# Gated cross-attention and gated FP8 feed-forward, each after layer normalisation

A Trainium2 kernel in raw Bass, and a series of changes to it. Each change is traced through the code, then its result is given.

The kernel walks one Python list, `order`, whose steps the tensor, scalar and vector engines unroll in the same sequence: context, token and exponential transposes ("C", "X", "T", "N"), high parts of the context rows ("R"), scores ("S"), masking and maximum ("M"), exponentials ("E"), weighted sums ("V", "A"), the second layer normalisation ("L"), weight rounding ("W") and the feed-forward steps ("H", "Y"). Transposes pass through a ring of three PSUM banks; for all but "N", ScalarE copies out a high part, VectorE subtracts it to form a low part, and three matmul products per term recover the precision of the scores. GpSimd computes the reciprocal square roots, the mask bias, the low parts of the context rows and the weight rounding, while the sync and scalar queues issue the loads. There is no automatic ordering: counting semaphores such as `filled`, `hi_ready`, `freed`, `var_ready` and `exp_ready` order every hand-over between engines, and `link` orders dependent operations on one engine.

## The reference

~~~python
import numpy as np
import jax
import jax.numpy as jnp
def _softmax(x, axis=-1):
    return jax.nn.softmax(x, axis=axis)
def _gelu(x):
    return jax.nn.gelu(x, approximate=True)
def _silu(x):
    return jax.nn.silu(x)
def _sigmoid(x):
    return jax.nn.sigmoid(x)
def _layernorm(x, axis=-1, eps=1e-05):
    m = jnp.mean(x, axis=axis, keepdims=True)
    v = jnp.var(x, axis=axis, keepdims=True)
    return (x - m) / jnp.sqrt(v + eps)
def _scatter_add(tgt, idx, src, axis=0):
    return tgt.at[idx].add(src)
def _segment_sum(src, seg, n):
    return jax.ops.segment_sum(src, seg, n)
kernel_name = 'mk_flamingo_gated_d1_seqx_r8_045ed4'
def setup_inputs(seed: int=0):
    np.random.seed(seed)
    _w = jnp.asarray
    def _rec_inputs():
        import jax
        import jax.numpy as jnp
        _rk = jax.random.key(seed)
        x = -0.000125 + 0.9999 * jax.random.normal(jax.random.fold_in(_rk, 1), (4, 256, 256), jnp.float32)
        _lenS = 256 - jax.random.randint(jax.random.fold_in(_rk, 7), (4,), 0, max(1, 256 // 4) + 1, jnp.int32)
        _lenS2 = 1601 - jax.random.randint(jax.random.fold_in(_rk, 8), (4,), 0, max(1, 1601 // 4) + 1, jnp.int32)
        _ctx_2048P = jax.random.normal(jax.random.fold_in(_rk, 11), (4, 16, 256), jnp.float32)
        _ctx_2048c = jax.random.dirichlet(jax.random.fold_in(_rk, 511), 0.3 * jnp.ones((16,), jnp.float32), (4, 1601))
        _ctx_2048t = jnp.einsum('bsk,bkd->bsd', _ctx_2048c, _ctx_2048P)
        _ctx_2048t = _ctx_2048t * jax.lax.rsqrt(jnp.mean(jnp.square(_ctx_2048t)) + 1e-12) * 0.953939
        ctx_2048 = -0.000514642 + 1.00011 * (_ctx_2048t + 0.3 * jax.random.normal(jax.random.fold_in(_rk, 611), (4, 1601, 256), jnp.float32))
        _validS = jnp.arange(256)[None, :] < _lenS[:, None]
        _validS2 = jnp.arange(1601)[None, :] < _lenS2[:, None]
        _causal = jnp.tril(jnp.ones((256, 256), dtype=bool))
        mask_BxS2_bk0 = jnp.logical_not(jnp.broadcast_to(_validS2[:, :], (4, 1601)))
        _g = jax.random.normal(jax.random.fold_in(_rk, 9001), (2, 1), jnp.float32)
        _g = jnp.sign(_g) * jnp.maximum(jnp.abs(_g), 1.0) + (_g == 0) * 1.0
        g_xattn = _g[0]
        g_ffn = _g[1]
        return (x, ctx_2048, mask_BxS2_bk0, g_xattn, g_ffn)
    x, ctx_2048, mask_BxS2_bk0, g_xattn, g_ffn = _rec_inputs()
    def _L0_xattn_setup():
        import jax, jax.numpy as jnp
        import numpy as np
        key = jax.random.key(seed)
        k1, k2, k3 = jax.random.split(key, 3)
        B, S, D, M = (8, 256, 256, 128)
        hidden_states = jax.random.normal(k1, (B, S, D), dtype=jnp.float32)
        memory_tokens = jax.random.normal(k2, (B, M, D), dtype=jnp.float32)
        memory_mask = jax.random.randint(k3, (B, M), 0, 2).astype(jnp.bool_)
        return {'hidden_states': hidden_states, 'memory_tokens': memory_tokens, 'memory_mask': memory_mask}
    _L0_xattn_all = _L0_xattn_setup()
    _L0_xattn_in = {k: v for k, v in _L0_xattn_all.items() if k in ()}
    del _L0_xattn_all
    def _L0_ffn_setup():
        import jax, jax.numpy as jnp
        import numpy as np
        BF16 = jnp.bfloat16
        E4M3 = jnp.float8_e4m3fn
        FEATURES = 256
        HIDDEN = 1024
        B, S = (4, 256)
        def _qdot(x, w, out_dtype=BF16):
            return jnp.dot(x.astype(E4M3), w.astype(E4M3), preferred_element_type=out_dtype)
        key = jax.random.key(seed)
        k1, k2, k3 = jax.random.split(key, 3)
        x = jax.random.normal(k1, (B, S, FEATURES), dtype=BF16)
        w_gating = jax.random.normal(k2, (2, FEATURES, HIDDEN), dtype=jnp.float32) / np.sqrt(FEATURES)
        w_linear = jax.random.normal(k3, (HIDDEN, FEATURES), dtype=jnp.float32) / np.sqrt(HIDDEN)
        return {'x': x, 'w_gating': w_gating, 'w_linear': w_linear}
    _L0_ffn_all = _L0_ffn_setup()
    _L0_ffn_in = {k: v for k, v in _L0_ffn_all.items() if k in ('w_gating', 'w_linear')}
    del _L0_ffn_all
    return {'x': x, 'ctx_2048': ctx_2048, 'mask_BxS2_bk0': mask_BxS2_bk0, 'g_xattn': g_xattn, 'g_ffn': g_ffn, 'L0_ffn_w_gating': _L0_ffn_in['w_gating'], 'L0_ffn_w_linear': _L0_ffn_in['w_linear']}
def reference(x, ctx_2048, mask_BxS2_bk0, g_xattn, g_ffn, L0_ffn_w_gating, L0_ffn_w_linear):
    import jax
    import jax.numpy as jnp
    def _L0_xattn_ref(hidden_states, memory_tokens, memory_mask):
        import jax, jax.numpy as jnp
        import numpy as np
        B, S, D = hidden_states.shape
        scale = 1.0 / jnp.sqrt(jnp.asarray(D, hidden_states.dtype))
        scores = jnp.einsum('bsd,bmd->bsm', hidden_states, memory_tokens) * scale
        neg_inf = jnp.asarray(-1e+30, scores.dtype)
        scores = jnp.where(memory_mask[:, None, :], scores, neg_inf)
        attn = jax.nn.softmax(scores, axis=-1)
        readout = jnp.einsum('bsm,bmd->bsd', attn, memory_tokens)
        valid_b = jnp.any(memory_mask, axis=-1)
        out = jnp.where(valid_b[:, None, None], readout, jnp.zeros_like(readout))
        return out
    def _L0_ffn_ref(x, w_gating, w_linear):
        import jax, jax.numpy as jnp
        import numpy as np
        BF16 = jnp.bfloat16
        E4M3 = jnp.float8_e4m3fn
        FEATURES = 256
        HIDDEN = 1024
        B, S = (4, 256)
        def _qdot(x, w, out_dtype=BF16):
            return jnp.dot(x.astype(E4M3), w.astype(E4M3), preferred_element_type=out_dtype)
        ff_gate = _qdot(x, w_gating[0])
        gate_value = jax.nn.gelu(ff_gate)
        ff1 = _qdot(x, w_gating[1])
        activations = gate_value * ff1
        outputs = _qdot(activations, w_linear)
        return outputs
    x = x + jnp.tanh(g_xattn[0]) * _L0_xattn_ref(_layernorm(x, axis=-1), ctx_2048, mask_BxS2_bk0)
    x = x + jnp.tanh(g_ffn[0]) * _L0_ffn_ref(_layernorm(x, axis=-1), L0_ffn_w_gating, L0_ffn_w_linear)
    return x
_drawn_inputs = setup_inputs
def setup_inputs(seed=0):
    import zlib
    import numpy as np
    out = dict(_drawn_inputs(seed))
    spreads = {}
    factors = {}
    for name, (base, spread) in spreads.items():
        noise = np.random.default_rng([zlib.crc32(name.encode()), seed]).standard_normal(out[name].shape)
        drawn = base * np.exp(spread * noise) if base else spread * noise
        out[name] = jnp.asarray(drawn.astype(out[name].dtype))
    for name, factor in factors.items():
        out[name] = (out[name] * factor).astype(out[name].dtype)
    return out
~~~

## The kernel

This version passes the check below.

~~~python
import concourse.bass as bass
from concourse import mybir
from contextlib import ExitStack
def gated_cross_attention_ffn(
    nc: bass.Bass,
    x: bass.AP,
    ctx_2048: bass.AP,
    mask_BxS2_bk0: bass.AP,
    g_xattn: bass.AP,
    g_ffn: bass.AP,
    w_gating: bass.AP,
    w_linear: bass.AP,
    out: bass.AP,
):
    f32, f32r = mybir.dt.float32, mybir.dt.float32r
    bf16, f8 = mybir.dt.bfloat16, mybir.dt.float8e4
    u8, u16 = mybir.dt.uint8, mybir.dt.uint16
    ALU = mybir.AluOpType
    ACT = mybir.ActivationFunctionType
    B, S, D = x.shape
    K = ctx_2048.shape[1]
    HID = w_gating.shape[2]
    P = 128
    KD = D // P
    QT = S // P
    J = B * QT
    NF = K // P
    NT = NF + 1
    TAIL = K - NF * P
    TPAD = TAIL + TAIL % 2
    KPAD = NF * P + TPAD
    GT = 4
    NG = (NT + GT - 1) // GT
    BANK = 512
    CF = (NG - 1) * KD + 1
    HT = HID // P
    HALF = BANK
    NH = B * S // HALF
    WC = 6
    RING = 3
    EPS = 1e-5
    SCALE = float(D) ** -0.5
    NEG = 1e30
    x_v = x.rearrange("b (q p) d -> p (b q) d", p=P)
    out_v = out.rearrange("b (q p) d -> (b q) p d", p=P)
    def c_fills(b):
        return [("C", b, i) for i in range(CF)]
    order = c_fills(0)[:4] + [("X", 0)] + c_fills(0)[4:] + [("R", 0)]
    for b in range(B):
        j = QT * b
        order.append(("S", j))
        if b == 0:
            order += [("M", j)] + [("X", i) for i in range(1, B)] + [("E", j)]
        else:
            p = j - 1
            order += [("T", p, 0), ("T", p, 1), ("M", j), ("T", p, 2), ("V", p, 0), ("T", p, 3), ("E", j), ("V", p, 1),
                      ("V", p, 2), ("V", p, 3), ("A", p)]
        order += [("S", j + 1)]
        t = [("T", j, g) for g in range(NG)]
        if b + 1 < B:
            c = c_fills(b + 1)
            order += [c[0], c[1], t[0], c[2], t[1], ("V", j, 0), ("M", j + 1), c[3], t[2], ("V", j, 1), c[4], c[5], t[3],
                      ("V", j, 2)]
            order += [("L", b - 1), ("N", b - 1)] if b >= 1 else []
            order += [c[6], ("E", j + 1), ("R", b + 1), ("V", j, 3), ("A", j)]
        else:
            order += [t[0], t[1], ("M", j + 1), t[2], ("V", j, 0), t[3], ("E", j + 1), ("V", j, 1), ("L", b - 1),
                      ("V", j, 2), ("N", b - 1), ("V", j, 3), ("A", j)]
        order += [("W", i) for i in [[0, 1], [2, 3], [4, 5], []][b]]
    h = [("H", i) for i in range(NH * HT)]
    y = [("Y", i) for i in range(J)]
    p = J - 1
    order += [("T", p, 0), ("T", p, 1), ("T", p, 2), h[0], ("V", p, 0), ("T", p, 3), h[1], ("V", p, 1), h[2],
              ("V", p, 2), h[3], ("V", p, 3), ("A", p), h[4], h[5], h[6], ("L", B - 1), h[7], ("N", B - 1),
              h[8], h[9], y[0], h[10], h[11], y[1], h[12], h[13], y[2], h[14], h[15], y[3]] + y[4:]
    fills = [s for s in order if s[0] in "XCTN"]
    at = {f: i for i, f in enumerate(fills)}
    at_hi = {f: i for i, f in enumerate(f for f in fills if f[0] != "N")}
    with ExitStack() as stack:
        def sb(name, shape, dt):
            return stack.enter_context(nc.sbuf_tensor(name, shape, dt))
        def ps(name, shape, dt):
            return stack.enter_context(nc.psum_tensor(name, shape, dt))
        def sem(name):
            return stack.enter_context(nc.semaphore(name))
        cn = [sb(f"cn{i}", [P, NT, D], f32) for i in range(2)]
        chl = [sb(f"chl{i}", [P, NT, 2 * D], f32r) for i in range(2)]
        cT_hi = sb("cT_hi", [P, KD, KPAD], f32r)
        cT_lo = sb("cT_lo", [P, KD, KPAD], f32r)
        sp = sb("sp", [P, 2, KPAD], f32)
        pT_hi = sb("pT_hi", [P, NT, P], f32r)
        pT_lo = sb("pT_lo", [P, NT, P], f32r)
        mrow = sb("mrow", [P, 2, K], u8)
        bias = sb("bias", [P, 2, K], bf16)
        xs = sb("xs", [P, J, D], f32)
        xT_hi = sb("xT_hi", [P, J, KD, P], f32r)
        xT_lo = sb("xT_lo", [P, J, KD, P], f32r)
        xn2 = sb("xn2", [P, QT, D], f32)
        x2T = sb("x2T", [P, KD, B * S], f8)
        ws = sb("ws", [P, 2, HID], f32)
        wc = sb("wc", [P, 2, HID], bf16)
        wq = sb("wq", [P, WC, HID], bf16)
        act = sb("act", [P, NH, HT, HALF], f8)
        xn = act[:, :, :, :].rearrange("p a b c -> p (a b c)").bitcast(f32).rearrange("p (j d) -> p j d", j=J)
        gate = sb("gate", [P, 2, HALF], bf16)
        ident = sb("ident", [P, P], f32)
        half_pow = sb("half_pow", [P, J], f32)
        st = sb("st", [P, J, 6], f32)
        mv = sb("mv", [P, J, 2], f32)
        ve = sb("ve", [P, J], f32)
        rstd = sb("rstd", [P, J], f32)
        st2 = sb("st2", [P, J, 6], f32)
        mv2 = sb("mv2", [P, J, 2], f32)
        ve2 = sb("ve2", [P, J], f32)
        rstd2 = sb("rstd2", [P, J], f32)
        graw = sb("graw", [P, 2], f32)
        tg = sb("tg", [P, 2], f32)
        mx = sb("mx", [P, J], f32)
        nb = sb("nb", [P, J], f32)
        vt = sb("vt", [P, J], f32)
        rs = sb("rs", [P, J], f32)
        ri = sb("ri", [P, J], f32)
        fo = sb("fo", [P, J], f32)
        w1 = wq[:, 0:4, :].rearrange("p (g k) h -> p g k h", g=2)
        w2 = wq[:, 4:6, :].rearrange("p c (t d) -> p (c t) d", d=D)
        scores = ps("scores", [P, NG, BANK], f32)
        ring = [ps(f"ring{i}", [P, BANK], f32) for i in range(RING)]
        pv = ps("pv", [P, BANK], f32)
        ybank = ring + [pv]
        x_in = [sem("x_in0"), sem("x_in1")]
        g_in = sem("g_in")
        c_in = [[sem(f"c_in{i}{g}") for g in range(NG)] for i in range(2)]
        m_in = [sem("m_in0"), sem("m_in1")]
        w_in = [sem("w_in0"), sem("w_in1")]
        pad_zero = sem("pad_zero")
        ident_ready = sem("ident_ready")
        pool_link = sem("pool_link")
        dve_link = sem("dve_link")
        tg_ready = sem("tg_ready")
        var_ready = sem("var_ready")
        rstd_ready = sem("rstd_ready")
        xn_ready = sem("xn_ready")
        bias_ready = sem("bias_ready")
        c_hi = sem("c_hi")
        c_lo = sem("c_lo")
        filled = sem("filled")
        hi_ready = sem("hi_ready")
        freed = sem("freed")
        scored = sem("scored")
        masked = sem("masked")
        nb_ready = sem("nb_ready")
        exp_ready = sem("exp_ready")
        pv_done = sem("pv_done")
        pv_used = sem("pv_used")
        var2_ready = sem("var2_ready")
        rstd2_ready = sem("rstd2_ready")
        xn2_ready = sem("xn2_ready")
        wc_ready = sem("wc_ready")
        w_ready = sem("w_ready")
        h_full = sem("h_full")
        gate_ready = sem("gate_ready")
        act_ready = sem("act_ready")
        y_full = sem("y_full")
        y_added = sem("y_added")
        out_done = sem("out_done")
        def group(g):
            return (GT * g, min(GT * g + GT, NF), P) if g < NG - 1 else (NF, NT, TAIL)
        def split_out(f, hi):
            if f[0] == "X":
                t = xT_hi if hi else xT_lo
                return t[:, QT * f[1]:QT * (f[1] + 1), :, :].rearrange("p q k n -> p (q k n)"), (P, BANK)
            if f[0] == "T":
                t = pT_hi if hi else pT_lo
                t0, t1, parts = group(f[2])
                return t[0:parts, t0:t1, :].rearrange("p t n -> p (t n)"), (parts, (t1 - t0) * P)
            t = cT_hi if hi else cT_lo
            g, k = divmod(f[2], KD)
            if g < NG - 1:
                return t[:, k, BANK * g:BANK * (g + 1)], (P, BANK)
            return t[:, :, NF * P:KPAD], (P, KD * TPAD)
        def bank_view(f, size):
            v = ring[at[f] % RING][0:size[0], 0:size[1]]
            return v.rearrange("p (k n) -> p k n", k=KD) if f[0] == "C" and f[2] == CF - 1 else v
        block = stack.enter_context(nc.Block())
        @block.sync
        def _(sp_eng):
            def load_ctx(b):
                if b >= 2:
                    sp_eng.wait_ge(filled, at[("C", b - 2, CF - 1)] + 1)
                    sp_eng.wait_ge(c_lo, NG * (b - 1))
                rows = ctx_2048[b, 0:NF * P, :].rearrange("(p t) d -> p t d", t=NF)
                for g in range(NG - 1):
                    t0, t1, _ = group(g)
                    sp_eng.dma_start(cn[b % 2][:, t0:t1, :], rows[:, t0:t1, :]).then_inc(c_in[b % 2][g], 16)
                if b == 0:
                    sp_eng.wait_ge(pad_zero, 2)
                sp_eng.dma_start(cn[b % 2][0:TAIL, NF, :], ctx_2048[b, NF * P:K, :]).then_inc(c_in[b % 2][NG - 1], 16)
            def load_mask(b):
                if b >= 2:
                    sp_eng.wait_ge(bias_ready, b - 1)
                sp_eng.dma_start(mrow[:, b % 2, :], mask_BxS2_bk0[b:b + 1, :].broadcast_to([P, K])).then_inc(m_in[b % 2], 16)
            def load_w(i):
                if i >= 2:
                    sp_eng.wait_ge(w_ready, i - 1)
                if i < 4:
                    src = w_gating[i // KD, P * (i % KD):P * (i % KD + 1), :]
                    dst = ws[:, i % 2, :]
                else:
                    src = w_linear[(i - 4) * HID // 2:(i - 3) * HID // 2, :].rearrange("(t p) d -> p t d", p=P)
                    dst = ws[:, i % 2, :].rearrange("p (t d) -> p t d", d=D)
                sp_eng.dma_start(dst, src).then_inc(w_in[i % 2], 16)
            load_ctx(0)
            load_mask(0)
            load_ctx(1)
            load_mask(1)
            load_w(0)
            load_w(1)
            load_ctx(2)
            load_mask(2)
            load_w(2)
            load_w(3)
            load_ctx(3)
            load_mask(3)
            load_w(4)
            load_w(5)
            for j in range(J):
                sp_eng.wait_ge(y_added, j + 1)
                sp_eng.dma_start(out_v[j], xs[:, j, :]).then_inc(out_done, 16)
            sp_eng.wait_ge(out_done, 16 * J)
        @block.gpsimd
        def _(pool):
            links = [0]
            def link(ins):
                links[0] += 1
                ins.then_inc(pool_link, 1)
                pool.wait_ge(pool_link, links[0])
            def mask_bias(b):
                pool.wait_ge(m_in[b % 2], 16 * (b // 2 + 1))
                if b >= 2:
                    pool.wait_ge(masked, QT * (b - 1))
                nc.gpsimd.tensor_scalar(bias[:, b % 2, 0:NF * P].rearrange("p (t k) -> p t k", t=NF),
                                        mrow[:, b % 2, 0:NF * P].rearrange("p (k t) -> p t k", t=NF),
                                        NEG, -NEG, ALU.mult, ALU.add)
                nc.gpsimd.tensor_scalar(bias[:, b % 2, NF * P:K], mrow[:, b % 2, NF * P:K],
                                        NEG, -NEG, ALU.mult, ALU.add).then_inc(bias_ready, 1)
            def ctx_lo(b):
                for g in range(NG):
                    t0, t1, parts = group(g)
                    pool.wait_ge(c_hi, NG * b + g + 1)
                    if g == NG - 1:
                        pool.wait_ge(c_lo, NG * b + g)
                    nc.gpsimd.tensor_tensor(chl[b % 2][0:parts, t0:t1, D:2 * D], cn[b % 2][0:parts, t0:t1, :],
                                            chl[b % 2][0:parts, t0:t1, 0:D].bitcast(f32), ALU.subtract).then_inc(c_lo, 1)
                pool.wait_ge(c_lo, NG * (b + 1))
            def round_w(i):
                pool.wait_ge(wc_ready, i + 1)
                link(nc.gpsimd.tensor_tensor(ws[:, i % 2, :], ws[:, i % 2, :], wc[:, i % 2, :], ALU.add))
                nc.gpsimd.tensor_tensor(wq[:, i, :], ws[:, i % 2, :], wc[:, i % 2, :], ALU.subtract).then_inc(w_ready, 1)
            link(nc.gpsimd.memset(ident[:], 0.0))
            nc.gpsimd.affine_select(out=ident[:], in_=ident[:], compare_op=ALU.not_equal, fill=1.0, base=0,
                                    pattern=[[-1, P]], channel_multiplier=1).then_inc(ident_ready, 1)
            link(nc.gpsimd.memset(half_pow[:], -0.5))
            pool.wait_ge(var_ready, 1)
            nc.gpsimd.tensor_tensor(rstd[:, 0:QT], ve[:, 0:QT], half_pow[:, 0:QT], ALU.pow).then_inc(rstd_ready, 1)
            mask_bias(0)
            ctx_lo(0)
            pool.wait_ge(var_ready, 2)
            nc.gpsimd.tensor_tensor(rstd[:, QT:J], ve[:, QT:J], half_pow[:, QT:J], ALU.pow).then_inc(rstd_ready, 1)
            mask_bias(1)
            for b in range(B):
                if b >= 1:
                    pool.wait_ge(var2_ready, QT * b)
                    j = QT * (b - 1)
                    nc.gpsimd.tensor_tensor(rstd2[:, j:j + QT], ve2[:, j:j + QT], half_pow[:, 0:QT],
                                            ALU.pow).then_inc(rstd2_ready, 1)
                if b + 1 < B:
                    ctx_lo(b + 1)
                    if b + 2 < B:
                        mask_bias(b + 2)
                    round_w(QT * b)
                    round_w(QT * b + 1)
            pool.wait_ge(var2_ready, J)
            nc.gpsimd.tensor_tensor(rstd2[:, J - QT:J], ve2[:, J - QT:J], half_pow[:, 0:QT], ALU.pow).then_inc(rstd2_ready, 1)
        @block.scalar
        def _(actor):
            def fill_hi(f):
                actor.wait_ge(filled, at[f] + 1)
                dst, size = split_out(f, True)
                nc.scalar.activation(dst, bank_view(f, size), ACT.Copy).then_inc(hi_ready, 1)
            def ctx_hi(b):
                if b >= 2:
                    actor.wait_ge(pv_done, QT * (b - 1))
                for g in range(NG):
                    t0, t1, parts = group(g)
                    actor.wait_ge(c_in[b % 2][g], 16 * (b // 2 + 1))
                    nc.scalar.activation(chl[b % 2][0:parts, t0:t1, 0:D], cn[b % 2][0:parts, t0:t1, :],
                                         ACT.Copy).then_inc(c_hi, 1)
            def exp(j):
                actor.wait_ge(nb_ready, j + 1)
                nc.scalar.activation(sp[:, j % 2, 0:K], sp[:, j % 2, 0:K], ACT.Exp, bias=nb[:, j:j + 1],
                                     scale=SCALE, accum_out=rs[:, j:j + 1]).then_inc(exp_ready, 1)
            actor.dma_start(xs[:, 0:QT, :], x_v[:, 0:QT, :]).then_inc(x_in[0], 16)
            actor.dma_start(graw[:, 0:1], g_xattn.rearrange("(a b) -> a b", a=1).broadcast_to([P, 1])).then_inc(g_in, 16)
            actor.dma_start(graw[:, 1:2], g_ffn.rearrange("(a b) -> a b", a=1).broadcast_to([P, 1])).then_inc(g_in, 16)
            actor.wait_ge(c_in[0][NG - 1], 16)
            actor.dma_start(xs[:, QT:J, :], x_v[:, QT:J, :]).then_inc(x_in[1], 16)
            def gelu(i):
                actor.wait_ge(h_full, i + 1)
                if i >= 2:
                    actor.wait_ge(act_ready, i - 1)
                nc.scalar.activation(gate[:, i % 2, :], scores[:, 2 * (i % 2), :],
                                     ACT.Gelu_apprx_tanh).then_inc(gate_ready, 1)
            for s in order:
                if s[0] in "XCT":
                    fill_hi(s)
                elif s[0] == "E":
                    if s[1] == 0:
                        actor.wait_ge(g_in, 32)
                        nc.scalar.activation(tg[:], graw[:], ACT.Tanh).then_inc(tg_ready, 1)
                    exp(s[1])
                elif s[0] == "R":
                    ctx_hi(s[1])
                elif s[0] == "H":
                    gelu(s[1])
        @block.vector
        def _(dve):
            links = [0]
            def link(ins):
                links[0] += 1
                ins.then_inc(dve_link, 1)
                dve.wait_ge(dve_link, links[0])
            def stats(tiles, src, st_, mv_, ve_, ready):
                for j in tiles:
                    last = nc.vector.bn_stats(st_[:, j, :], src[:, j, :])
                link(last)
                for j in tiles:
                    last = nc.vector.bn_aggr(mv_[:, j, :], st_[:, j, :])
                link(last)
                a, z = tiles[0], tiles[-1] + 1
                nc.vector.tensor_scalar(ve_[:, a:z], mv_[:, a:z, 1], EPS, None, ALU.add).then_inc(ready, 1)
            def normed(j):
                nc.vector.tensor_scalar(xn[:, j, :], xs[:, j, :], mv[:, j, 0:1], rstd[:, j:j + 1],
                                        ALU.subtract, ALU.mult).then_inc(xn_ready, 1)
            def fill_lo(f):
                dve.wait_ge(hi_ready, at_hi[f] + 1)
                dst, size = split_out(f, False)
                hi, _ = split_out(f, True)
                nc.vector.tensor_tensor(dst, bank_view(f, size), hi.bitcast(f32), ALU.subtract).then_inc(freed, 1)
            def mask_max(j):
                b = j // QT
                dve.wait_ge(scored, j + 1)
                dve.wait_ge(bias_ready, b + 1)
                if j >= 2:
                    dve.wait_ge(filled, at[("T", j - 2, NG - 1)] + 1)
                nc.vector.tensor_tensor_reduce(
                    out=sp[:, j % 2, 0:K], in0=scores[:, :, :].rearrange("p a b -> p (a b)")[:, 0:K],
                    in1=bias[:, b % 2, :], scale=1.0, scalar=-3e38, op0=ALU.add, op1=ALU.max,
                    accum_out=mx[:, j:j + 1]).then_inc(masked, 1)
                dve.wait_ge(masked, j + 1)
                nc.vector.tensor_scalar(nb[:, j:j + 1], mx[:, j:j + 1], -SCALE, None, ALU.mult).then_inc(nb_ready, 1)
            def add_attention(j):
                if j == 0:
                    dve.wait_ge(tg_ready, 1)
                nc.vector.tensor_scalar(vt[:, j:j + 1], mx[:, j:j + 1], -0.5 * NEG, tg[:, 0:1],
                                        ALU.is_gt, ALU.mult)
                dve.wait_ge(exp_ready, j + 1)
                link(nc.vector.reciprocal(ri[:, j:j + 1], rs[:, j:j + 1]))
                link(nc.vector.tensor_tensor(fo[:, j:j + 1], ri[:, j:j + 1], vt[:, j:j + 1], ALU.mult))
                dve.wait_ge(pv_done, j + 1)
                link(nc.vector.scalar_tensor_tensor(out=xs[:, j, :], in0=pv[:, D:2 * D], scalar=fo[:, j:j + 1],
                                                    in1=xs[:, j, :], op0=ALU.mult, op1=ALU.add))
                nc.vector.scalar_tensor_tensor(out=xs[:, j, :], in0=pv[:, 0:D], scalar=fo[:, j:j + 1],
                                               in1=xs[:, j, :], op0=ALU.mult, op1=ALU.add).then_inc(pv_used, 1)
                dve.wait_ge(pv_used, j + 1)
                stats([j], xs, st2, mv2, ve2, var2_ready)
            def normed2(b):
                dve.wait_ge(rstd2_ready, b + 1)
                if b >= 1:
                    dve.wait_ge(filled, at[("N", b - 1)] + 1)
                for q in range(QT):
                    j = QT * b + q
                    nc.vector.tensor_scalar(xn2[:, q, :], xs[:, j, :], mv2[:, j, 0:1], rstd2[:, j:j + 1],
                                            ALU.subtract, ALU.mult).then_inc(xn2_ready, 1)
            def to_e4m3(b):
                f = ("N", b)
                dve.wait_ge(filled, at[f] + 1)
                nc.vector.tensor_copy(x2T[:, :, S * b:S * (b + 1)],
                                      ring[at[f] % RING][:, :].rearrange("p (k n) -> p k n", k=KD),
                                      saturate=False).then_inc(freed, 1)
            def w_grid(i):
                dve.wait_ge(w_in[i % 2], 16 * (i // 2 + 1))
                if i >= 2:
                    dve.wait_ge(w_ready, i - 1)
                top = ws[:, i % 2, :].bitcast(u16).rearrange("p (n two) -> p n two", two=2)[:, :, 1]
                link(nc.vector.tensor_scalar(wc[:, i % 2, :].bitcast(u16), top, 0x7F80, None, ALU.bitwise_and))
                nc.vector.tensor_scalar(wc[:, i % 2, :], wc[:, i % 2, :], 2.0 ** -6, 1.5 * 2.0 ** 20,
                                        ALU.max, ALU.mult).then_inc(wc_ready, 1)
            def hidden(i):
                dve.wait_ge(gate_ready, i + 1)
                nc.vector.tensor_tensor(act[:, i // HT, i % HT, :], scores[:, 2 * (i % 2) + 1, :], gate[:, i % 2, :],
                                        ALU.mult, saturate=False).then_inc(act_ready, 1)
            nc.vector.memset(cn[0][64:96, NF, :], 0.0).then_inc(pad_zero, 1)
            nc.vector.memset(cn[1][64:96, NF, :], 0.0).then_inc(pad_zero, 1)
            def add_ffn(j):
                dve.wait_ge(y_full, j + 1)
                nc.vector.scalar_tensor_tensor(out=xs[:, j, :], in0=ybank[j % 4][:, 0:D], scalar=tg[:, 1:2],
                                               in1=xs[:, j, :], op0=ALU.mult, op1=ALU.add).then_inc(y_added, 1)
            dve.wait_ge(x_in[0], 16)
            stats(list(range(QT)), xs, st, mv, ve, var_ready)
            for s in order:
                if s[0] in "XCT":
                    if s == ("C", 0, 2):
                        dve.wait_ge(rstd_ready, 1)
                        for j in range(QT):
                            normed(j)
                    if s == ("X", 1):
                        dve.wait_ge(rstd_ready, 2)
                        for j in range(QT, J):
                            normed(j)
                    fill_lo(s)
                    if s == ("X", 0):
                        dve.wait_ge(x_in[1], 16)
                        stats(list(range(QT, J)), xs, st, mv, ve, var_ready)
                elif s[0] == "N":
                    to_e4m3(s[1])
                elif s[0] == "M":
                    mask_max(s[1])
                elif s[0] == "A":
                    add_attention(s[1])
                elif s[0] == "L":
                    normed2(s[1])
                elif s[0] == "W":
                    w_grid(s[1])
                elif s[0] == "H":
                    hidden(s[1])
                elif s[0] == "Y":
                    add_ffn(s[1])
        @block.tensor
        def _(pe):
            def fill(f):
                n = at[f]
                if n >= RING:
                    pe.wait_ge(freed, n - RING + 1)
                bank = ring[n % RING]
                if f[0] == "X":
                    pe.wait_ge(xn_ready, QT * (f[1] + 1))
                    todo = [(bank[:, (KD * q + k) * P:(KD * q + k + 1) * P], xn[:, QT * f[1] + q, k * P:(k + 1) * P], P)
                            for q in range(QT) for k in range(KD)]
                elif f[0] == "N":
                    pe.wait_ge(xn2_ready, QT * (f[1] + 1))
                    todo = [(bank[:, (QT * k + q) * P:(QT * k + q + 1) * P], xn2[:, q, k * P:(k + 1) * P], P)
                            for k in range(KD) for q in range(QT)]
                elif f[0] == "T":
                    j, g = f[1], f[2]
                    pe.wait_ge(exp_ready, j + 1)
                    t0, t1, parts = group(g)
                    todo = [(bank[0:parts, (t - t0) * P:(t - t0 + 1) * P], sp[:, j % 2, t * P:t * P + parts], P)
                            for t in range(t0, t1)]
                else:
                    b, (g, k) = f[1], divmod(f[2], KD)
                    pe.wait_ge(c_in[b % 2][g], 16 * (b // 2 + 1))
                    if g < NG - 1:
                        todo = [(bank[:, t * P:(t + 1) * P], cn[b % 2][:, GT * g + t, k * P:(k + 1) * P], P)
                                for t in range(GT)]
                    else:
                        todo = [(bank[:, k * TPAD:(k + 1) * TPAD], cn[b % 2][0:TPAD, NF, k * P:(k + 1) * P], TPAD)
                                for k in range(KD)]
                for dst, src, parts in todo:
                    last = nc.tensor.transpose(dst, src, ident[0:parts, 0:parts])
                last.then_inc(filled, 1)
            def score(j):
                b = j // QT
                if j >= 1:
                    pe.wait_ge(masked, j)
                for g in range(NG):
                    need = at[("C", b, min(KD * g + KD - 1, CF - 1))]
                    if g == 0:
                        need = max(need, at[("X", b)])
                    pe.wait_ge(freed, need + 1)
                    n = min(BANK, KPAD - BANK * g)
                    dst, cols = scores[:, g, 0:n], slice(BANK * g, BANK * g + n)
                    for k in range(KD):
                        nc.tensor.matmul(dst, xT_hi[:, j, k, :], cT_hi[:, k, cols], start=(k == 0), stop=False)
                        nc.tensor.matmul(dst, xT_hi[:, j, k, :], cT_lo[:, k, cols], start=False, stop=False)
                        last = nc.tensor.matmul(dst, xT_lo[:, j, k, :], cT_hi[:, k, cols], start=False,
                                                stop=(k == KD - 1))
                last.then_inc(scored, 1)
            def weigh(j, g):
                b = j // QT
                if g == 0 and j >= 1:
                    pe.wait_ge(pv_used, j)
                pe.wait_ge(freed, at[("T", j, g)] + 1)
                pe.wait_ge(c_lo, NG * b + g + 1)
                t0, t1, parts = group(g)
                for t in range(t0, t1):
                    if t > 0:
                        nc.tensor.matmul(pv[:, 0:D], pT_lo[0:parts, t, :], chl[b % 2][0:parts, t, 0:D],
                                         start=False, stop=False)
                    last = nc.tensor.matmul(pv[:, :], pT_hi[0:parts, t, :], chl[b % 2][0:parts, t, :],
                                            start=(t == 0), stop=(t == NT - 1))
                    if t == 0:
                        nc.tensor.matmul(pv[:, 0:D], pT_lo[0:parts, t, :], chl[b % 2][0:parts, t, 0:D],
                                         start=False, stop=False)
                if g == NG - 1:
                    last.then_inc(pv_done, 1)
            def hidden(i):
                if i == 0:
                    pe.wait_ge(w_ready, WC)
                if i % HT == 0:
                    last_n = ("N", (i // HT + 1) * HALF // S - 1)
                    pe.wait_ge(freed, at[last_n] + 1)
                if i < 2:
                    pe.wait_ge(masked, J)
                else:
                    pe.wait_ge(act_ready, i - 1)
                tokens = slice(HALF * (i // HT), HALF * (i // HT + 1))
                for part in range(2):
                    for k in range(KD):
                        last = nc.tensor.matmul(scores[:, 2 * (i % 2) + part, :],
                                                w1[:, part, k, P * (i % HT):P * (i % HT + 1)],
                                                x2T[:, k, tokens], start=(k == 0), stop=(k == KD - 1))
                last.then_inc(h_full, 1)
            def project(j):
                half, q = divmod(j, HALF // P)
                if j < 4:
                    pe.wait_ge(pv_used, J)
                    pe.wait_ge(freed, len(fills))
                else:
                    pe.wait_ge(y_added, j - 3)
                pe.wait_ge(act_ready, HT * (half + 1))
                for t in range(HT):
                    last = nc.tensor.matmul(ybank[j % 4][:, 0:D], act[:, half, t, P * q:P * (q + 1)], w2[:, t, :],
                                            start=(t == 0), stop=(t == HT - 1))
                last.then_inc(y_full, 1)
            pe.wait_ge(ident_ready, 1)
            for s in order:
                if s[0] in "XCTN":
                    fill(s)
                elif s[0] == "S":
                    score(s[1])
                elif s[0] == "V":
                    weigh(s[1], s[2])
                elif s[0] == "H":
                    hidden(s[1])
                elif s[0] == "Y":
                    project(s[1])
_INS = ['x', 'ctx_2048', 'mask_BxS2_bk0', 'g_xattn', 'g_ffn', 'L0_ffn_w_gating', 'L0_ffn_w_linear']
_OUTS = [((4, 256, 256), 'float32')]
def kernel(**inputs):
    import numpy as _np
    import concourse.bacc as _bacc
    from concourse import mybir as _mybir
    from concourse.bass_utils import run_bass_kernel_spmd as _run
    nc = _bacc.Bacc("TRN2", target_bir_lowering=False, num_devices=1)
    arrays, args = {}, []
    for name in _INS:
        a = _np.ascontiguousarray(inputs[name])
        arrays[f"in_{name}_dram"] = a
        args.append(nc.dram_tensor(f"in_{name}_dram", a.shape, _mybir.dt.from_np(a.dtype), kind="ExternalInput").ap())
    for i, (shape, dtype) in enumerate(_OUTS):
        dt = _mybir.dt.from_np(_np.dtype(dtype))
        args.append(nc.dram_tensor(f"out_{i}_dram", shape, dt, kind="ExternalOutput").ap())
    gated_cross_attention_ffn(nc, *args)
    r = _run(nc, [arrays], core_ids=[0])
    got = tuple(r.results[0][f"out_{i}_dram"] for i in range(len(_OUTS)))
    return got[0]
~~~

## The check

Each version is built for the chip and then run in the instruction-level simulator with its race detector on. The run must end, and the outputs must be finite and agree with the reference within bounds. A version can fail by a data race (a PSUM bank conflict among them), a semaphore race, a deadlock, NaN or inf, wrong values, a read of memory that it has not written, or a refusal by the build. The simulator fills memory that was never written with NaN and refuses most reads of bytes that still belong to an earlier tile.

## Change 1, to the kernel above

~~~diff
--- before.py
+++ after.py
@@ -45,12 +45,12 @@
     out_v = out.rearrange("b (q p) d -> (b q) p d", p=P)
     def c_fills(b):
         return [("C", b, i) for i in range(CF)]
-    order = c_fills(0)[:4] + [("X", 0)] + c_fills(0)[4:] + [("R", 0)]
+    order = c_fills(0) + [("X", 0), ("R", 0)]
     for b in range(B):
         j = QT * b
         order.append(("S", j))
         if b == 0:
-            order += [("M", j)] + [("X", i) for i in range(1, B)] + [("E", j)]
+            order += [("M", j), ("E", j)] + [("X", i) for i in range(1, B)]
         else:
             p = j - 1
             order += [("T", p, 0), ("T", p, 1), ("M", j), ("T", p, 2), ("V", p, 0), ("T", p, 3), ("E", j), ("V", p, 1),
@@ -263,9 +263,9 @@
             pool.wait_ge(var_ready, 1)
             nc.gpsimd.tensor_tensor(rstd[:, 0:QT], ve[:, 0:QT], half_pow[:, 0:QT], ALU.pow).then_inc(rstd_ready, 1)
             mask_bias(0)
-            ctx_lo(0)
             pool.wait_ge(var_ready, 2)
             nc.gpsimd.tensor_tensor(rstd[:, QT:J], ve[:, QT:J], half_pow[:, QT:J], ALU.pow).then_inc(rstd_ready, 1)
+            ctx_lo(0)
             mask_bias(1)
             for b in range(B):
                 if b >= 1:
@@ -300,10 +300,11 @@
                 nc.scalar.activation(sp[:, j % 2, 0:K], sp[:, j % 2, 0:K], ACT.Exp, bias=nb[:, j:j + 1],
                                      scale=SCALE, accum_out=rs[:, j:j + 1]).then_inc(exp_ready, 1)
             actor.dma_start(xs[:, 0:QT, :], x_v[:, 0:QT, :]).then_inc(x_in[0], 16)
+            actor.dma_start(xs[:, QT:J, :], x_v[:, QT:J, :]).then_inc(x_in[1], 16)
             actor.dma_start(graw[:, 0:1], g_xattn.rearrange("(a b) -> a b", a=1).broadcast_to([P, 1])).then_inc(g_in, 16)
             actor.dma_start(graw[:, 1:2], g_ffn.rearrange("(a b) -> a b", a=1).broadcast_to([P, 1])).then_inc(g_in, 16)
-            actor.wait_ge(c_in[0][NG - 1], 16)
-            actor.dma_start(xs[:, QT:J, :], x_v[:, QT:J, :]).then_inc(x_in[1], 16)
+            actor.wait_ge(g_in, 32)
+            nc.scalar.activation(tg[:], graw[:], ACT.Tanh).then_inc(tg_ready, 1)
             def gelu(i):
                 actor.wait_ge(h_full, i + 1)
                 if i >= 2:
@@ -314,9 +315,6 @@
                 if s[0] in "XCT":
                     fill_hi(s)
                 elif s[0] == "E":
-                    if s[1] == 0:
-                        actor.wait_ge(g_in, 32)
-                        nc.scalar.activation(tg[:], graw[:], ACT.Tanh).then_inc(tg_ready, 1)
                     exp(s[1])
                 elif s[0] == "R":
                     ctx_hi(s[1])
@@ -358,11 +356,11 @@
                     accum_out=mx[:, j:j + 1]).then_inc(masked, 1)
                 dve.wait_ge(masked, j + 1)
                 nc.vector.tensor_scalar(nb[:, j:j + 1], mx[:, j:j + 1], -SCALE, None, ALU.mult).then_inc(nb_ready, 1)
-            def add_attention(j):
                 if j == 0:
                     dve.wait_ge(tg_ready, 1)
                 nc.vector.tensor_scalar(vt[:, j:j + 1], mx[:, j:j + 1], -0.5 * NEG, tg[:, 0:1],
                                         ALU.is_gt, ALU.mult)
+            def add_attention(j):
                 dve.wait_ge(exp_ready, j + 1)
                 link(nc.vector.reciprocal(ri[:, j:j + 1], rs[:, j:j + 1]))
                 link(nc.vector.tensor_tensor(fo[:, j:j + 1], ri[:, j:j + 1], vt[:, j:j + 1], ALU.mult))
@@ -407,20 +405,18 @@
                                                in1=xs[:, j, :], op0=ALU.mult, op1=ALU.add).then_inc(y_added, 1)
             dve.wait_ge(x_in[0], 16)
             stats(list(range(QT)), xs, st, mv, ve, var_ready)
+            dve.wait_ge(rstd_ready, 1)
+            for j in range(QT):
+                normed(j)
+            dve.wait_ge(x_in[1], 16)
+            stats(list(range(QT, J)), xs, st, mv, ve, var_ready)
             for s in order:
                 if s[0] in "XCT":
-                    if s == ("C", 0, 2):
-                        dve.wait_ge(rstd_ready, 1)
-                        for j in range(QT):
-                            normed(j)
                     if s == ("X", 1):
                         dve.wait_ge(rstd_ready, 2)
                         for j in range(QT, J):
                             normed(j)
                     fill_lo(s)
-                    if s == ("X", 0):
-                        dve.wait_ge(x_in[1], 16)
-                        stats(list(range(QT, J)), xs, st, mv, ve, var_ready)
                 elif s[0] == "N":
                     to_e4m3(s[1])
                 elif s[0] == "M":
~~~

The change reorders batch 0's fills, issues both `xs` loads and the `Tanh` up front, moves the second `rstd` ahead of `ctx_lo(0)`, computes `vt` in `mask_max`, and runs both `stats` calls before the vector loop. Two things are to be checked: whether every wait on `var_ready` and `rstd_ready` can be met in the new order, and whether `vt` is complete before `fo` reads it.

The vector queue opens with the two `pad_zero` memsets, waits for `x_in[0]` at 16, and its first `stats` raises `var_ready` to 1. The pool answers with `rstd_ready` 1, which admits `normed(0)` and `normed(1)`. The next wait, `x_in[1]` at 16, is for a load that the scalar queue issues with no wait in front, so the second `stats` makes `var_ready` 2 without any fill. The pool passes `mask_bias(0)`, meets 2, and posts `rstd_ready` 2 before `ctx_lo(0)`. The wait for 2 at `("X", 1)` is met.

`vt[:, j:j + 1]` is written in `mask_max(j)` after `dve.wait_ge(masked, j + 1)` settles `mx`, and after `tg_ready` 1. The only `Tanh` precedes the scalar loop. Each `("M", j)` stands before `("A", j)`, where `link` waits for `reciprocal`. The Trainium skill's page "PSUM — Partial Sum Buffer" says that the VectorE queue is strict FIFO and attached increments fire on completion, so that wait covers the earlier `vt` write before `fo` reads it.

Verdict: it passes the check.

Result: the version passed the check.

## Change 2, on top of change 1

~~~diff
--- before.py
+++ after.py
@@ -209,8 +209,10 @@
                     src = w_linear[(i - 4) * HID // 2:(i - 3) * HID // 2, :].rearrange("(t p) d -> p t d", p=P)
                     dst = ws[:, i % 2, :].rearrange("p (t d) -> p t d", d=D)
                 sp_eng.dma_start(dst, src).then_inc(w_in[i % 2], 16)
+            sp_eng.dma_start(xs[:, 0:QT, :], x_v[:, 0:QT, :]).then_inc(x_in[0], 16)
             load_ctx(0)
             load_mask(0)
+            sp_eng.dma_start(xs[:, QT:J, :], x_v[:, QT:J, :]).then_inc(x_in[1], 16)
             load_ctx(1)
             load_mask(1)
             load_w(0)
@@ -299,8 +301,6 @@
                 actor.wait_ge(nb_ready, j + 1)
                 nc.scalar.activation(sp[:, j % 2, 0:K], sp[:, j % 2, 0:K], ACT.Exp, bias=nb[:, j:j + 1],
                                      scale=SCALE, accum_out=rs[:, j:j + 1]).then_inc(exp_ready, 1)
-            actor.dma_start(xs[:, 0:QT, :], x_v[:, 0:QT, :]).then_inc(x_in[0], 16)
-            actor.dma_start(xs[:, QT:J, :], x_v[:, QT:J, :]).then_inc(x_in[1], 16)
             actor.dma_start(graw[:, 0:1], g_xattn.rearrange("(a b) -> a b", a=1).broadcast_to([P, 1])).then_inc(g_in, 16)
             actor.dma_start(graw[:, 1:2], g_ffn.rearrange("(a b) -> a b", a=1).broadcast_to([P, 1])).then_inc(g_in, 16)
             actor.wait_ge(g_in, 32)
~~~

The change moves the two loads of `xs` from the scalar queue to the sync queue, one ahead of `load_ctx(0)` and one after `load_mask(0)`. Two things are to be checked: whether the `pad_zero` wait inside `load_ctx(0)` is satisfied without needing the later `x_in[1]` load, and whether each reader of `xs` still waits on the `x_in` semaphore of its half.

`load_ctx(0)` issues three group loads and then meets `sp_eng.wait_ge(pad_zero, 2)`. Both increments come from the `nc.vector.memset` calls on `cn[0]` and `cn[1]`, which stand in the vector block ahead of `dve.wait_ge(x_in[0], 16)` and need no load. `load_mask(0)` has no wait for b = 0, so the sync queue reaches the load of `xs[:, QT:J, :]`. Before waiting on `x_in[1]`, the vector queue needs from other queues only `x_in[0]`, whose load is now first on the sync queue, and `rstd_ready` 1, which the pool posts after `var_ready` 1. No circle forms.

Each half of `xs` keeps its own semaphore, raised by 16 by one DMA. The first `stats` and `normed(0)`, `normed(1)` follow the `x_in[0]` wait. The second `stats` follows the `x_in[1]` wait, and `normed(2)` to `normed(7)`, `add_attention`, `normed2` and `add_ffn` come later on that same queue. The tensor engine reads `xn`, not `xs`, and the output DMA waits for `y_added`. Every reader stays covered whichever queue issues the loads.

Verdict: it passes the check.

Result: the version passed the check.

## Change 3, to the kernel above

~~~diff
--- before.py
+++ after.py
@@ -45,12 +45,12 @@
     out_v = out.rearrange("b (q p) d -> (b q) p d", p=P)
     def c_fills(b):
         return [("C", b, i) for i in range(CF)]
-    order = c_fills(0)[:4] + [("X", 0)] + c_fills(0)[4:] + [("R", 0)]
+    order = c_fills(0) + [("X", 0), ("R", 0)]
     for b in range(B):
         j = QT * b
         order.append(("S", j))
         if b == 0:
-            order += [("M", j)] + [("X", i) for i in range(1, B)] + [("E", j)]
+            order += [("M", j), ("E", j)] + [("X", i) for i in range(1, B)]
         else:
             p = j - 1
             order += [("T", p, 0), ("T", p, 1), ("M", j), ("T", p, 2), ("V", p, 0), ("T", p, 3), ("E", j), ("V", p, 1),
@@ -263,9 +263,9 @@
             pool.wait_ge(var_ready, 1)
             nc.gpsimd.tensor_tensor(rstd[:, 0:QT], ve[:, 0:QT], half_pow[:, 0:QT], ALU.pow).then_inc(rstd_ready, 1)
             mask_bias(0)
-            ctx_lo(0)
             pool.wait_ge(var_ready, 2)
             nc.gpsimd.tensor_tensor(rstd[:, QT:J], ve[:, QT:J], half_pow[:, QT:J], ALU.pow).then_inc(rstd_ready, 1)
+            ctx_lo(0)
             mask_bias(1)
             for b in range(B):
                 if b >= 1:
@@ -300,10 +300,11 @@
                 nc.scalar.activation(sp[:, j % 2, 0:K], sp[:, j % 2, 0:K], ACT.Exp, bias=nb[:, j:j + 1],
                                      scale=SCALE, accum_out=rs[:, j:j + 1]).then_inc(exp_ready, 1)
             actor.dma_start(xs[:, 0:QT, :], x_v[:, 0:QT, :]).then_inc(x_in[0], 16)
+            actor.dma_start(xs[:, QT:J, :], x_v[:, QT:J, :]).then_inc(x_in[1], 16)
             actor.dma_start(graw[:, 0:1], g_xattn.rearrange("(a b) -> a b", a=1).broadcast_to([P, 1])).then_inc(g_in, 16)
             actor.dma_start(graw[:, 1:2], g_ffn.rearrange("(a b) -> a b", a=1).broadcast_to([P, 1])).then_inc(g_in, 16)
-            actor.wait_ge(c_in[0][NG - 1], 16)
-            actor.dma_start(xs[:, QT:J, :], x_v[:, QT:J, :]).then_inc(x_in[1], 16)
+            actor.wait_ge(g_in, 32)
+            nc.scalar.activation(tg[:], graw[:], ACT.Tanh).then_inc(tg_ready, 1)
             def gelu(i):
                 actor.wait_ge(h_full, i + 1)
                 if i >= 2:
@@ -314,9 +315,6 @@
                 if s[0] in "XCT":
                     fill_hi(s)
                 elif s[0] == "E":
-                    if s[1] == 0:
-                        actor.wait_ge(g_in, 32)
-                        nc.scalar.activation(tg[:], graw[:], ACT.Tanh).then_inc(tg_ready, 1)
                     exp(s[1])
                 elif s[0] == "R":
                     ctx_hi(s[1])
@@ -358,11 +356,11 @@
                     accum_out=mx[:, j:j + 1]).then_inc(masked, 1)
                 dve.wait_ge(masked, j + 1)
                 nc.vector.tensor_scalar(nb[:, j:j + 1], mx[:, j:j + 1], -SCALE, None, ALU.mult).then_inc(nb_ready, 1)
-            def add_attention(j):
                 if j == 0:
                     dve.wait_ge(tg_ready, 1)
                 nc.vector.tensor_scalar(vt[:, j:j + 1], mx[:, j:j + 1], -0.5 * NEG, tg[:, 0:1],
                                         ALU.is_gt, ALU.mult)
+            def add_attention(j):
                 dve.wait_ge(exp_ready, j + 1)
                 link(nc.vector.reciprocal(ri[:, j:j + 1], rs[:, j:j + 1]))
                 link(nc.vector.tensor_tensor(fo[:, j:j + 1], ri[:, j:j + 1], vt[:, j:j + 1], ALU.mult))
@@ -418,12 +416,12 @@
                         for j in range(QT, J):
                             normed(j)
                     fill_lo(s)
-                    if s == ("X", 0):
-                        dve.wait_ge(x_in[1], 16)
-                        stats(list(range(QT, J)), xs, st, mv, ve, var_ready)
                 elif s[0] == "N":
                     to_e4m3(s[1])
                 elif s[0] == "M":
+                    if s[1] == 0:
+                        dve.wait_ge(x_in[1], 16)
+                        stats(list(range(QT, J)), xs, st, mv, ve, var_ready)
                     mask_max(s[1])
                 elif s[0] == "A":
                     add_attention(s[1])
~~~

The change reorders batch 0's fills, issues both `xs` loads and the `Tanh` early, computes `vt` in `mask_max`, puts the second `rstd` before `ctx_lo(0)`, and runs the second `stats` just before `mask_max(0)`. Two things are to be checked: whether `var_ready` reaches 2 without depending on work the pool queues behind that wait, and whether `vt` is computed from settled `mx` and `tg`.

The second `stats` now runs at `("M", 0)`, after the eight fills C0 to C6 and X0. Those fills need `c_in`, `freed`, `hi_ready` and, for X0, `xn_ready` 2. The last comes from `normed(0)` and `normed(1)` at `("C", 0, 2)`, which wait for `rstd_ready` 1; the pool posts that ahead of its wait for `var_ready` 2. The `x_in[1]` load is issued early on the scalar queue with no wait in front. So `var_ready` reaches 2 using nothing that the pool holds behind that wait. `mask_max(0)` then needs `bias_ready` 1, from `mask_bias(0)`, also ahead of it. The pool posts `rstd_ready` 2 before `ctx_lo(0)`, in time for `("X", 1)`.

`mx[:, j:j + 1]` is produced by the instruction that raises `masked`, and `dve.wait_ge(masked, j + 1)` stands before `vt` is computed. `tg` has one writer, the `Tanh` ahead of the scalar loop behind `g_in` 32, and `mask_max(0)` waits for `tg_ready` 1 before the first read. In `add_attention`, the linked `reciprocal` follows `vt` on the FIFO vector queue, so `fo` reads a finished column.

Verdict: it passes the check.

Result: the version passed the check.

## Change 4, on top of change 1

~~~diff
--- before.py
+++ after.py
@@ -45,12 +45,12 @@
     out_v = out.rearrange("b (q p) d -> (b q) p d", p=P)
     def c_fills(b):
         return [("C", b, i) for i in range(CF)]
-    order = c_fills(0) + [("X", 0), ("R", 0)]
+    order = c_fills(0)[:4] + [("X", 0)] + c_fills(0)[4:] + [("R", 0)]
     for b in range(B):
         j = QT * b
         order.append(("S", j))
         if b == 0:
-            order += [("M", j), ("E", j)] + [("X", i) for i in range(1, B)]
+            order += [("M", j)] + [("X", i) for i in range(1, B)] + [("E", j)]
         else:
             p = j - 1
             order += [("T", p, 0), ("T", p, 1), ("M", j), ("T", p, 2), ("V", p, 0), ("T", p, 3), ("E", j), ("V", p, 1),
@@ -263,9 +263,9 @@
             pool.wait_ge(var_ready, 1)
             nc.gpsimd.tensor_tensor(rstd[:, 0:QT], ve[:, 0:QT], half_pow[:, 0:QT], ALU.pow).then_inc(rstd_ready, 1)
             mask_bias(0)
+            ctx_lo(0)
             pool.wait_ge(var_ready, 2)
             nc.gpsimd.tensor_tensor(rstd[:, QT:J], ve[:, QT:J], half_pow[:, QT:J], ALU.pow).then_inc(rstd_ready, 1)
-            ctx_lo(0)
             mask_bias(1)
             for b in range(B):
                 if b >= 1:
@@ -300,11 +300,10 @@
                 nc.scalar.activation(sp[:, j % 2, 0:K], sp[:, j % 2, 0:K], ACT.Exp, bias=nb[:, j:j + 1],
                                      scale=SCALE, accum_out=rs[:, j:j + 1]).then_inc(exp_ready, 1)
             actor.dma_start(xs[:, 0:QT, :], x_v[:, 0:QT, :]).then_inc(x_in[0], 16)
-            actor.dma_start(xs[:, QT:J, :], x_v[:, QT:J, :]).then_inc(x_in[1], 16)
             actor.dma_start(graw[:, 0:1], g_xattn.rearrange("(a b) -> a b", a=1).broadcast_to([P, 1])).then_inc(g_in, 16)
             actor.dma_start(graw[:, 1:2], g_ffn.rearrange("(a b) -> a b", a=1).broadcast_to([P, 1])).then_inc(g_in, 16)
-            actor.wait_ge(g_in, 32)
-            nc.scalar.activation(tg[:], graw[:], ACT.Tanh).then_inc(tg_ready, 1)
+            actor.wait_ge(c_in[0][NG - 1], 16)
+            actor.dma_start(xs[:, QT:J, :], x_v[:, QT:J, :]).then_inc(x_in[1], 16)
             def gelu(i):
                 actor.wait_ge(h_full, i + 1)
                 if i >= 2:
@@ -315,6 +314,9 @@
                 if s[0] in "XCT":
                     fill_hi(s)
                 elif s[0] == "E":
+                    if s[1] == 0:
+                        actor.wait_ge(g_in, 32)
+                        nc.scalar.activation(tg[:], graw[:], ACT.Tanh).then_inc(tg_ready, 1)
                     exp(s[1])
                 elif s[0] == "R":
                     ctx_hi(s[1])
@@ -356,11 +358,11 @@
                     accum_out=mx[:, j:j + 1]).then_inc(masked, 1)
                 dve.wait_ge(masked, j + 1)
                 nc.vector.tensor_scalar(nb[:, j:j + 1], mx[:, j:j + 1], -SCALE, None, ALU.mult).then_inc(nb_ready, 1)
+            def add_attention(j):
                 if j == 0:
                     dve.wait_ge(tg_ready, 1)
                 nc.vector.tensor_scalar(vt[:, j:j + 1], mx[:, j:j + 1], -0.5 * NEG, tg[:, 0:1],
                                         ALU.is_gt, ALU.mult)
-            def add_attention(j):
                 dve.wait_ge(exp_ready, j + 1)
                 link(nc.vector.reciprocal(ri[:, j:j + 1], rs[:, j:j + 1]))
                 link(nc.vector.tensor_tensor(fo[:, j:j + 1], ri[:, j:j + 1], vt[:, j:j + 1], ALU.mult))
~~~

The change restores the earlier fill order, pool order, second `xs` load, `Tanh` position and `vt` placement, while both `stats` calls and the first `normed` calls stay ahead of the vector loop. Two things are to be checked: whether the vector engine's up-front wait on `x_in[1]` can be met before any fill is freed, and whether `rstd_ready` reaches 2 with `ctx_lo(0)` ahead of it.

The load behind `x_in[1]` follows `actor.wait_ge(c_in[0][NG - 1], 16)` on the scalar queue, ahead of the scalar loop. That semaphore is raised by the tail load in `load_ctx(0)`, which needs `pad_zero` 2. The two memsets that raise it open the vector queue, before any wait. Of the vector's other early waits, `x_in[0]` is raised by a load with no wait in front, and `rstd_ready` 1 needs from other engines only `var_ready` 1 from the first `stats`. So `x_in[1]` reaches 16 with `freed` still 0, and `var_ready` becomes 2 before the vector loop starts. Each half of `ve` is written once and read after its own count.

`ctx_lo(0)` needs `c_hi` 1 to 4, raised by `ctx_hi(0)` at `("R", 0)`, which follows eight fills on the scalar queue. X0 has its `xn_ready` 2 from the up-front `normed` calls, and the vector's part of those fills waits only for `hi_ready`. The first vector wait for `rstd_ready` 2 is at `("X", 1)`. Before it, `mask_max(0)` needs `bias_ready` 1, and `mask_bias(0)` precedes `ctx_lo(0)`. The pool therefore finishes `ctx_lo(0)`, finds `var_ready` at 2, and posts `rstd_ready` 2.

Verdict: it passes the check.

Result: the version passed the check.

## Change 5, to the kernel above

~~~diff
--- before.py
+++ after.py
@@ -300,10 +300,11 @@
                 nc.scalar.activation(sp[:, j % 2, 0:K], sp[:, j % 2, 0:K], ACT.Exp, bias=nb[:, j:j + 1],
                                      scale=SCALE, accum_out=rs[:, j:j + 1]).then_inc(exp_ready, 1)
             actor.dma_start(xs[:, 0:QT, :], x_v[:, 0:QT, :]).then_inc(x_in[0], 16)
+            actor.dma_start(xs[:, QT:J, :], x_v[:, QT:J, :]).then_inc(x_in[1], 16)
             actor.dma_start(graw[:, 0:1], g_xattn.rearrange("(a b) -> a b", a=1).broadcast_to([P, 1])).then_inc(g_in, 16)
             actor.dma_start(graw[:, 1:2], g_ffn.rearrange("(a b) -> a b", a=1).broadcast_to([P, 1])).then_inc(g_in, 16)
-            actor.wait_ge(c_in[0][NG - 1], 16)
-            actor.dma_start(xs[:, QT:J, :], x_v[:, QT:J, :]).then_inc(x_in[1], 16)
+            actor.wait_ge(g_in, 32)
+            nc.scalar.activation(tg[:], graw[:], ACT.Tanh).then_inc(tg_ready, 1)
             def gelu(i):
                 actor.wait_ge(h_full, i + 1)
                 if i >= 2:
~~~

The change issues the second `xs` load without the `c_in` wait and adds a `Tanh` into `tg` before the scalar loop, keeping the one at the first `E` step. Two things are to be checked: whether every vector read of `tg` is ordered against both writes given the wait for `tg_ready` at 1, and whether readers of `xs[:, QT:J, :]` are still covered by `x_in[1]`.

`tg` is written twice on ScalarE, before the loop and at `("E", 0)`, so `tg_ready` ends at 2 while the vector waits only for 1. The first vector read is in `add_attention(0)`. In `order`, `("A", 0)` stands after `("C", 1, 0)`, whose `fill_lo` waits for `hi_ready` 12: eight fills of batch 0, then X1 to X3, then this one. ScalarE issues that twelfth `fill_hi` after the second `Tanh` and `exp(0)`. The Trainium skill's page "PSUM — Partial Sum Buffer" describes the ScalarE queue as strict FIFO with attached increments firing on completion, so the wait covers both writes. No vector read of `tg` precedes the second write, and `add_ffn` reads it later still.

`xs[:, QT:J, :]` is still filled by one DMA that raises `x_in[1]` by 16. The second `stats`, after `("X", 0)`, waits for it, and all later vector uses follow on that queue. The dropped `c_in` wait only delayed the load and the scalar work behind it; `ctx_hi(0)` has its own waits on `c_in[0][g]`. The added `g_in` 32 wait is met by two loads issued just above it.

Verdict: it passes the check.

Result: the version passed the check.
